# A change to a kernel

A Trainium2 kernel in raw Bass. Each change is traced through the code before it is run; then its result is given, and at the end why.

## The inputs

From the reference program:

~~~python
kernel_name = 'mk_sandwich_d2_jaxref_r8_f7cb27'
~~~

The reference program's inputs, by name, type and shape:

~~~text
L0_attn_x: float32 [16, 512, 128]
L0_attn_ln_g: float32 [128]
L0_attn_ln_b: float32 [128]
L0_attn_W_hidden: float32 [128, 512]
L0_attn_b_hidden: float32 [512]
L0_attn_W_qk: float32 [128, 128]
L0_attn_b_qk: float32 [128]
L0_attn_os_gamma: float32 [2, 128]
L0_attn_os_beta: float32 [2, 128]
L0_attn_W_out: float32 [256, 128]
L0_attn_b_out: float32 [128]
L0_ffn_W_r: float32 [128, 128]
L0_ffn_W_k: float32 [128, 128]
L0_ffn_W_v: float32 [128, 128]
L0_ffn_mu_r: float32 [128]
L0_ffn_mu_k: float32 [128]
L1_attn_Wq: float32 [128, 128]
L1_attn_Wk: float32 [128, 128]
L1_attn_Wv: float32 [128, 128]
L1_attn_Wo: float32 [128, 128]
L1_ffn_gamma_x: float32 [128]
L1_ffn_gamma_slot: float32 [128]
L1_ffn_slot_embeds: float32 [8, 64, 128]
L1_ffn_w1: float32 [128, 512]
L1_ffn_w2: float32 [512, 128]
~~~

## The kernel

This version passes the check below. Parts that the changes do not touch are left out, as marked.

~~~python
from contextlib import ExitStack
import numpy as np
import concourse.bass as bass
from concourse import mybir
from concourse.alu_op_type import AluOpType as ALU
F32 = mybir.dt.float32
BF16 = mybir.dt.bfloat16
ACT = mybir.ActivationFunctionType
AXX = mybir.AxisListType.X
P = 128
B = 16
N = 512
T = N // P
D = 128
HID = 256
NH, DH = 16, 8
HH = NH // 2
E_T = 512
FF = 512
# ... lines 20 to 26 left out
def live(b):
    return not isinstance(b, int) or 0 <= b < B
def upto(engine, sem, value):
    if not isinstance(value, int) or value > 0:
        engine.wait_ge(sem, value)
# ... lines 32 to 39 left out
def qk_rows(turned=False):
    half, d, h = np.meshgrid(np.arange(2), np.arange(DH), np.arange(HH), indexing="ij")
    d = (d + DH // 2) % DH if turned else d
    return ((half * HH + h) * DH + d).reshape(-1)
def constants():
# ... lines 45 to 48 left out
    tables = {
        "ident": np.eye(P),
# ... lines 51 to 57 left out
class Core:
    def __init__(self, nc, ctx, dram):
        self.nc, self.ctx, self.dram = nc, ctx, dram
        self.x = self.sb("x", [P, B, T, D])
        self.ps = ctx.enter_context(nc.psum_tensor("ps", [P, 8, N], F32))
        self.ident = self.sb("ident", [P, P])
        self.ident_bf = self.sb("ident_bf", [P, P], BF16)
# ... lines 65 to 67 left out
    def sb(self, name, shape, dtype=F32):
        return self.ctx.enter_context(self.nc.sbuf_tensor(name, shape, dtype))
    def sem(self, name):
        return self.ctx.enter_context(self.nc.semaphore(name))
# ... lines 72 to 78 stand in the diff
        handle = self.nc.alloc_semaphore(name=f"{self.prefix}_{name}")
        self.sems.append(handle)
        return handle
    def free_semaphores(self):
        self.nc.clear_and_free_semaphores(self.sems)
        self.nc.all_engine_barrier()
class Stats:
    def __init__(self, layer, name, with_shift=False):
        self.stats = layer.sb(f"{name}_stats", [P, T, 6])
        self.moments = layer.sb(f"{name}_moments", [P, T, 2])
        self.shifted = layer.sb(f"{name}_shifted", [P, T])
# ... lines 90 to 107 left out
        last = nc.vector.bn_aggr(st.moments[:, t, :], st.stats[:, t, :])
# ... lines 109 to 117 left out
def take_shift(core, pool, st, b):
    nc = core.nc
    nc.gpsimd.tensor_tensor(st.minus_mean[:, :], st.moments[:, :, 0], core.minus_one[:, :],
                            ALU.mult).then_inc(st.shifted_done, 1)
    pool.wait_ge(st.shifted_done, 2 * b + 2)
    pool.wait_ge(st.rstd_done, b + 1)
    nc.gpsimd.tensor_tensor(st.shift[:, :], st.minus_mean[:, :], st.rstd[:, :],
                            ALU.mult).then_inc(st.shift_done, 1)
def normalize_act(nc, st, dst, src):
    for t in range(T):
        last = nc.scalar.activation(dst(t), src(t), ACT.Identity, bias=st.shift[:, t:t + 1],
                                    scale=st.rstd[:, t:t + 1])
# ... lines 130 to 132 left out
        last = nc.vector.tensor_scalar(dst(t), src(t), st.moments[:, t, 0:1], st.rstd[:, t:t + 1],
                                       ALU.subtract, ALU.mult)
    return last
def set_up(core):
    nc, dram = core.nc, core.dram
    with ExitStack() as ctx:
        L = Layer(core, "setup", ctx)
        loaded = L.sem("loaded")
        with nc.Block() as block:
            @block.sync
            def _(sp):
                sp.dma_start(core.ident[:, :], dram["ident"]).then_inc(loaded, 16)
# ... lines 145 to 151 left out
def gated_attention(core):
    nc, dram, x, ps = core.nc, core.dram, core.x, core.ps
    with ExitStack() as ctx:
        L = Layer(core, "gau", ctx)
# ... lines 156 to 187 left out
        out_mm, y_ok, z_ok, x_ok = L.sem("out_mm"), L.sem("y_ok"), L.sem("z_ok"), L.sem("x_ok")
        BK_NT, BK_VALUE, BK_GATE, BK_SCORE = 0, 1, 3, 5
        BK_QK, BK_ATTN, BK_OUT = 0, 5, 7
# ... lines 191 to 202 left out
        with nc.Block() as block:
# ... lines 204 to 216 left out
            def _(dve):
                dve.wait_ge(weights_in, W_IN)
                def step(s, u):
                    g, f, gu, fu = s + 2, s + 1, u, 1 - u
# ... lines 221 to 223 left out
                    if live(s):
                        for i, (kt, bank, at) in enumerate(SCORES):
                            dve.wait_ge(score_mm, 3 * s + bank + 1)
# ... lines 227 to 250 left out
                    if live(s):
                        dve.wait_ge(gate_ok, s + 1)
                        upto(dve, out_mm, s)
                        for j in range(2):
                            dve.wait_ge(attn_mm, 2 * s + j + 1)
                            nc.vector.tensor_tensor(gatedT[:, j, :], ps[:, BK_ATTN + j, :], gateT[:, u, j, :],
                                                    ALU.mult).then_inc(gated_ok, 1)
# ... lines 258 to 261 left out
                    if live(s):
                        dve.wait_ge(out_mm, s + 1)
                        dve.wait_ge(a_bias_ok, s + 1)
                        upto(dve, z_ok, s)
                        nc.vector.tensor_tensor(y[:, :, :], ps[:, BK_OUT, :].rearrange("p (t d) -> p t d", t=T),
                                                a_bias[:, u, :, :], ALU.add).then_inc(y_ok, 1)
                        dve.wait_ge(y_ok, s + 1)
# ... lines 269 to 274 left out
            def _(pool):
                pool.wait_ge(weights_in, W_IN)
                def step(s, u):
                    g, f, gu, fu = s + 2, s + 1, u, 1 - u
# ... lines 279 to 287 left out
                    if live(f):
                        pool.wait_ge(qk_act_ok, f + 1)
                        upto(pool, score_mm, 3 * f)
                        nc.gpsimd.tensor_tensor(q_aff[:, :], qk_act[:, :], os_gamma[:, 0:1].broadcast_to([P, N]),
                                                ALU.mult).then_inc(q_aff_ok, 1)
# ... lines 293 to 297 left out
                        nc.gpsimd.tensor_scalar(kT[:, :], qk_act[:, :], os_gamma[:, 1:2], os_beta[:, 1:2],
                                                ALU.mult, ALU.add).then_inc(qk_ok, 1)
# ... lines 300 to 306 left out
            def _(act):
                act.wait_ge(weights_in, W_IN)
                def step(s, u):
                    f, fu = s + 1, 1 - u
                    if live(f):
                        act.wait_ge(nT_mm, f + 1)
                        nc.scalar.activation(nT[:, :], ps[:, BK_NT, :], ACT.Identity, bias=ln_b,
                                             scale=ln_g).then_inc(nT_ok, 1)
                    if live(s):
                        upto(act, attn_mm, 2 * s)
                        for bank, w in ((0, N), (1, N), (2, width(2))):
                            act.wait_ge(relu_ok, 3 * s + bank + 1)
                            nc.scalar.activation(prob[:, bank, 0:w], relu[:, bank, 0:w],
                                                 ACT.Square).then_inc(prob_ok, 1)
                    if live(f):
                        act.wait_ge(value_pre_ok, f + 1)
                        upto(act, attn_mm, 2 * (f - 1))
                        nc.scalar.activation(value[:, fu, :, :], value_pre[:, :, :], ACT.Silu).then_inc(value_ok, 1)
                        upto(act, gated_ok, 2 * (f - 1))
                        act.wait_ge(gate_mm, f + 1)
                        for j in range(2):
                            last = nc.scalar.activation(gateT[:, fu, j, :], ps[:, BK_GATE + j, :], ACT.Silu,
                                                        bias=b_gate[:, j:j + 1])
                        last.then_inc(gate_ok, 1)
                        act.wait_ge(qk_mm, f + 1)
                        upto(act, qk_ok, f)
                        nc.scalar.activation(qk_act[:, :], ps[:, BK_QK, :], ACT.Silu,
                                             bias=b_qk).then_inc(qk_act_ok, 1)
                run_steps(act, step, -2, 1, 13, B)
            @block.tensor
            def _(pe):
                pe.wait_ge(weights_in, W_IN)
                def step(s, u):
                    f, fu = s + 1, 1 - u
# ... lines 341 to 346 left out
                    if live(s):
                        pe.wait_ge(qk_ok, s + 1)
                        upto(pe, y_ok, s)
                        for kt, bank, at in SCORES:
                            last = nc.tensor.matmul(ps[:, BK_SCORE + bank, at:at + width(kt)],
# ... lines 352 to 361 left out
                    if live(s):
                        pe.wait_ge(value_ok, s + 1)
                        pe.wait_ge(prob_ok, 3 * s + 3)
                        for j in range(2):
                            for i, (kt, bank, at) in enumerate(SCORES):
                                last = nc.tensor.matmul(ps[:, BK_ATTN + j, kt * P:N],
                                                        value[:, u, kt, j * P:j * P + P],
                                                        prob[:, bank, at:at + width(kt)], start=i == 0, stop=i == T - 1)
# ... lines 370 to 378 left out
                    if live(s):
                        pe.wait_ge(gated_ok, 2 * s + 2)
                        for t in range(T):
                            for j in range(2):
                                last = nc.tensor.matmul(ps[:, BK_OUT, t * D:t * D + D],
                                                        gatedT[:, j, t * P:t * P + P], w_out[:, j, :],
# ... lines 385 to 390 stand in the diff
        L = Layer(core, "mix", ctx)
        w_r, w_k, w_v = L.sb("w_r", [P, D]), L.sb("w_k", [P, D]), L.sb("w_v", [P, D])
        mu = L.sb("mu", [P, 2])
# ... lines 394 to 407 left out
        out_mm, y_ok, z_ok, x_ok = L.sem("out_mm"), L.sem("y_ok"), L.sem("z_ok"), L.sem("x_ok")
# ... lines 409 to 412 left out
        with nc.Block() as block:
# ... lines 414 to 418 left out
            def _(dve):
                nc.vector.memset(aT[:, 0:1], 0.0).then_inc(zero_ok, 1)
                def step(s, u):
                    m, g = s + 4, s + 2
                    if live(g):
                        dve.wait_ge(aT_ok, g + 1)
                        upto(dve, mixed_ok, 2 * g)
                        nc.vector.tensor_tensor(step_aT[:, :], aT[:, 1:1 + N], aT[:, 0:N],
                                                ALU.subtract).then_inc(step_ok, 1)
                        dve.wait_ge(step_ok, g + 1)
                        upto(dve, k_mm, g)
                        nc.vector.scalar_tensor_tensor(mixed_k[:, :], step_aT[:, :], mu_k, aT[:, 0:N],
                                                       ALU.mult, ALU.add).then_inc(mixed_ok, 1)
                        upto(dve, r_mm, g)
                        nc.vector.scalar_tensor_tensor(mixed_r[:, :], step_aT[:, :], mu_r, aT[:, 0:N],
                                                       ALU.mult, ALU.add).then_inc(mixed_ok, 1)
# ... lines 435 to 437 left out
                    if live(s):
                        dve.wait_ge(out_mm, s + 1)
                        dve.wait_ge(r_ok, s + 1)
                        upto(dve, z_ok, s - 1)
                        nc.vector.tensor_tensor(y[:, u, :, :], ps[:, BK_OUT, :].rearrange("p (t d) -> p t d", t=T),
                                                r[:, u, :, :], ALU.mult).then_inc(y_ok, 1)
                        dve.wait_ge(y_ok, s + 1)
# ... lines 445 to 453 left out
                def step(s, u):
                    h, p, done = s + 3, s - 1, s - 2
                    if live(h):
                        upto(pool, a_ok, h)
                        take_rstd(core, pool, ln_x, h)
                        take_shift(core, pool, ln_x, h)
                    if live(p):
                        upto(pool, z_ok, p)
                        take_rstd(core, pool, ln_y, p)
                        take_shift(core, pool, ln_y, p)
                    if live(done):
                        pool.wait_ge(z_ok, done + 1)
                        pool.sem_inc(core.tick, 1)
                        nc.gpsimd.tensor_tensor(x[:, done, :, :], x[:, done, :, :], z[:, :, :],
                                                ALU.add).then_inc(x_ok, 1)
                run_steps(pool, step, -3, 3, 11, B + 2)
            @block.scalar
            def _(act):
                def step(s, u):
# ... lines 473 to 478 left out
                    if live(g):
                        act.wait_ge(aT_mm, g + 1)
                        upto(act, mixed_ok, 2 * g)
                        nc.scalar.copy(aT[:, 1:1 + N], ps[:, BK_AT, :]).then_inc(aT_ok, 1)
# ... lines 483 to 500 left out
            def _(pe):
                def step(s, u):
                    h, f = s + 3, s + 1
                    if live(f):
                        pe.wait_ge(mixed_ok, 2 * f + 1)
                        upto(pe, relu_ok, f)
                        nc.tensor.matmul(ps[:, BK_K, :], w_k[:, :], mixed_k[:, :], start=True,
                                         stop=True).then_inc(k_mm, 1)
                        pe.wait_ge(mixed_ok, 2 * f + 2)
                        upto(pe, r_ok, f)
                        for t in range(T):
                            last = nc.tensor.matmul(ps[:, BK_R, t * D:t * D + D], mixed_r[:, t * P:t * P + P],
                                                    w_r[:, :], start=True, stop=True)
                        last.then_inc(r_mm, 1)
                    if live(s):
                        pe.wait_ge(k_act_ok, s + 1)
                        upto(pe, y_ok, s)
                        for t in range(T):
                            last = nc.tensor.matmul(ps[:, BK_OUT, t * D:t * D + D], k_act[:, t * P:t * P + P],
                                                    w_v[:, :], start=True, stop=True)
                        last.then_inc(out_mm, 1)
                    if live(h):
                        pe.wait_ge(a_ok, h + 1)
                        upto(pe, aT_ok, h)
                        for t in range(T):
                            last = nc.tensor.transpose(ps[:, BK_AT, t * P:t * P + P], a[:, t, :], core.ident[:, :])
                        last.then_inc(aT_mm, 1)
# ... lines 528 to 532 left out
SLOTS = 20
# ... lines 534 to 541 left out
    earlier = [(name, b) for b, name in uses[:at] if live(b)]
    return earlier[-1] if earlier else None
def top_unit_parts(n, i):
    half, j = divmod(n, SLOTS // 2)
# ... lines 546 to 553 left out
def causal_attention(core):
    nc, dram, x, ps = core.nc, core.dram, core.x, core.ps
    with ExitStack() as ctx:
        L = Layer(core, "att", ctx)
# ... lines 558 to 567 left out
        ones = L.sb("ones", [2, N], BF16)
        v = L.sb("v", [P, 2, T, NH, 32])
        top = L.sb("top", [P, T, NH])
        top_parts = L.sb("top_parts", [P, 2, T, 2, HH], BF16)
        top_row = L.sb("top_row", [2 * HH, N], BF16)
# ... lines 573 to 586 left out
        top_mm, top_ok, hi_ok, parts_ok = L.sem("top_mm"), L.sem("top_ok"), L.sem("hi_ok"), L.sem("parts_ok")
        row_mm, row_ok, row_in = L.sem("row_mm"), L.sem("row_ok"), L.sem("row_in")
# ... lines 589 to 591 left out
        o_T_mm, o_T_ok, out_mm, y_ok, z_ok, x_ok = (L.sem("o_T_mm"), L.sem("o_T_ok"), L.sem("out_mm"), L.sem("y_ok"),
                                                    L.sem("z_ok"), L.sem("x_ok"))
        BK_SCORE, BK_TOP, BK_ATTN, BK_SHARED = 0, 2, 6, 7
# ... lines 595 to 604 left out
        with nc.Block() as block:
# ... lines 606 to 619 left out
                def step(s, u):
                    g, m = s + 2, s + 1
                    if live(s):
                        load_top_row(s, 1, u)
                        sp.wait_ge(score_mm, SLOTS * (2 * s + 1))
                    if live(g):
                        load_stacks(g, 0, u)
                    if live(m):
                        load_top_row(m, 0, 1 - u)
                    if live(g):
                        if live(s):
                            sp.wait_ge(score_mm, SLOTS * (2 * s + 2))
                        load_stacks(g, 1, u)
# ... lines 633 to 748 left out
                def step(s, u):
                    l, g, p = s + 3, s + 2, s - 1
                    for n in range(SLOTS):
                        if live(s):
                            keep_causal(s, n)
                        if live(g):
                            for w, slot in ((0, 5), (1, 10)):
                                if n == slot:
                                    add_rotated(g, w)
                                if n == slot + 1:
                                    take_rest(g, w, 0)
                                if n == slot + 3:
                                    take_rest(g, w, 1)
                        if live(p) and n == 12:
                            take_rstd(core, pool, ln_y, p)
                        if live(p) and n == 16:
                            pool.wait_ge(z_ok, p + 1)
                            pool.sem_inc(core.tick, 1)
                            nc.gpsimd.tensor_tensor(x[:, p, :, :], x[:, p, :, :], z[:, :, :],
                                                    ALU.add).then_inc(x_ok, 1)
                        if live(l) and n == 14:
                            take_rstd(core, pool, ln_x, l)
# ... lines 771 to 775 left out
            def _(act):
# ... lines 777 to 802 left out
                def step(s, u):
                    g, m, p = s + 2, s + 1, s - 1
                    for n in range(SLOTS):
# ... lines 806 to 818 left out
                        if live(p) and n == 5:
                            act.wait_ge(o_T_mm, p + 1)
                            upto(act, out_mm, p)
                            nc.scalar.copy(o_T[:, :], shared).then_inc(o_T_ok, 1)
# ... lines 823 to 825 left out
                        if live(p) and n == 7:
                            act.wait_ge(out_mm, p + 1)
                            upto(act, z_ok, p)
                            nc.scalar.copy(y[:, :, :], shared_td).then_inc(y_ok, 1)
# ... lines 830 to 838 left out
            def _(pe):
# ... lines 840 to 853 left out
                def top_unit(m, n, i, u):
                    if n % (SLOTS // 2) == 0 and i == 0:
                        pe.wait_ge(stack_in[n // (SLOTS // 2)], STACK_IN * (m + 1))
                    if i == 0:
                        upto(pe, top_ok, SLOTS * m + n - 1)
                    bank = ps[:, BK_TOP + n % 2 * 2 + i, :]
                    parts, (mask_at, masks) = top_unit_parts(n, i)
                    for j, (qt, head, c) in enumerate(parts):
                        nc.tensor.matmul(bank[:, c:c + (qt + 1) * P], q_stack[0:KS, u, head, qt * P:qt * P + P],
                                         k_stack[0:KS, u, head, 0:(qt + 1) * P], start=j == 0, stop=False,
                                         skip_group_check=True)
                    if masks == 1:
                        out = bank[:, mask_at:mask_at + P]
                    else:
                        stride = P if mask_at == 2 * P else 2 * P
                        out = bank.rearrange("p (i c) -> p i c", c=P)[:, mask_at // P::stride // P, :]
                    last = nc.tensor.matmul(out, core.ident_bf[:, :], future_bf[:, 0:masks, :], start=False,
                                            stop=True, skip_group_check=True)
                    if i == 1:
                        last.then_inc(top_mm, 1)
# ... lines 874 to 891 left out
                def use_shared(s, task):
# ... lines 893 to 898 left out
                    elif name in ("top_early", "top_late"):
                        pe.wait_ge(row_ok, 2 * b + 1 + (name == "top_late"))
# ... lines 901 to 907 left out
                    elif name == "out":
                        pe.wait_ge(y_ok, b + 1)
# ... lines 910 to 917 left out
                def top_rows(b, half):
                    pe.wait_ge(parts_ok, 2 * b + half + 1)
# ... lines 920 to 922 left out
                    last.then_inc(row_mm, 1)
                def step(s, u):
                    g, m, p = s + 2, s + 1, s - 1
                    for n in range(SLOTS):
# ... lines 927 to 942 left out
                        for slot, task, ahead in SHARED:
# ... lines 944 to 968 left out
                            elif task.startswith("natural"):
                                natural(s, int(task[-1]))
                            elif task == "oT":
                                pe.wait_ge(o_ok, GROUPS * p + GROUPS)
                                for t in range(T):
                                    last = nc.tensor.transpose(shared_td[:, t, :], o[:, t, :, :].rearrange(
                                        "p h d -> p (h d)"), core.ident[:, :])
                                last.then_inc(o_T_mm, 1)
                            elif task == "out":
# ... lines 978 to 981 left out
                                last.then_inc(out_mm, 1)
# ... lines 983 to 990 left out
def soft_mixture(core):
    nc, dram, x, ps = core.nc, core.dram, core.x, core.ps
    with ExitStack() as ctx:
        L = Layer(core, "moe", ctx)
        w1, w2 = L.sb("w1", [P, FF]), L.sb("w2", [P, FF // P, D])
# ... lines 996 to 998 left out
        slotT, slotT_bf = L.sb("slotT", [P, E_T]), L.sb("slotT_bf", [P, E_T], BF16)
        ones = L.sb("ones", [2, P], BF16)
        a, unit = L.sb("a", [P, T, D]), L.sb("unit", [P, T, D])
# ... lines 1002 to 1010 stand in the diff
        slot_out = L.sb("slot_out", [P, T, D + 1])
        y_rsum, y, z = L.sb("y_rsum", [P, T]), L.sb("y", [P, T, D]), L.sb("z", [P, T, D])
        ln_x, rms, ln_y = Stats(L, "ln_x"), Stats(L, "rms"), Stats(L, "ln_y")
        weights_in, made = L.sem("weights_in"), L.sem("made")
        a_ok, mean_sq_ok, rrms_ok, unit_ok = L.sem("a_ok"), L.sem("mean_sq_ok"), L.sem("rrms_ok"), L.sem("unit_ok")
        token_ok, tokenT_mm, tokenT_ok, tokenT_bf_ok = (L.sem("token_ok"), L.sem("tokenT_mm"), L.sem("tokenT_ok"),
# ... lines 1017 to 1023 stand in the diff
        slot_out_mm, slot_out_ok = L.sem("slot_out_mm"), L.sem("slot_out_ok")
# ... lines 1025 to 1031 stand in the diff
        def wide_sums(bank):
            return ps[:, BK_WIDE + bank, 0:2 * (D + 1)].rearrange("p (t c) -> p t c", t=2)[:, :, D]
        w_loads = [(w1[:, :], dram["w1"]), (w2[:, :, :], dram["w2"].rearrange("(j p) d -> p j d", p=P)),
                   (gamma_row[:, :], dram["gamma_x"].partition_broadcast(P)),
# ... lines 1036 to 1039 left out
        def take_rrms(pool, k):
            pool.wait_ge(rms.moments_done, k + 1)
            nc.gpsimd.tensor_tensor(mean_sq[:, :], rms.moments[:, :, 0], rms.moments[:, :, 0],
                                    ALU.mult).then_inc(mean_sq_ok, 1)
# ... lines 1044 to 1053 left out
        with nc.Block() as block:
# ... lines 1055 to 1059 left out
            def _(dve):
                nc.vector.memset(ones[:, :], 1.0)
                nc.vector.memset(token[:, :, :, D:D + 1], 1.0)
                nc.vector.memset(slot_out[:, :, D:D + 1], 1.0)
# ... lines 1064 to 1066 left out
                for t in range(T):
                    last = nc.vector.scalar_tensor_tensor(slot_n[:, t, :], slot_raw[:, t, :], rrms[:, t:t + 1],
                                                          gamma_slot_row[:, :], ALU.mult, ALU.mult)
                last.then_inc(made, 1)
                dve.wait_ge(made, 2)
                nc.vector.tensor_copy(slotT[:, :], ps[:, 0, :]).then_inc(made, 1)
                dve.wait_ge(made, 3)
                nc.vector.tensor_copy(slotT_bf[:, :], slotT[:, :])
# ... lines 1075 to 1078 left out
            def _(pe):
                pe.wait_ge(made, 1)
                for t in range(T):
                    last = nc.tensor.transpose(ps[:, 0, t * P:t * P + P], slot_n[:, t, :], core.ident[:, :])
                last.then_inc(made, 1)
# ... lines 1084 to 1134 stand in the diff
                        upto(dve, tokenT_mm, g)
                        for t in range(T):
# ... lines 1137 to 1156 stand in the diff
                        normalize(nc, ln_y, lambda t: z[:, t, :], lambda t: y[:, t, :]).then_inc(z_ok, 1)
                run_steps(dve, step, -2, 1, 13, B)
            @block.gpsimd
            def _(pool):
                def step(s, u):
# ... lines 1162 to 1168 stand in the diff
                    if live(g):
                        take_rstd(core, pool, ln_x, g)
                        take_rrms(pool, g + 1)
                    if live(s):
                        take_rstd(core, pool, ln_y, s)
                        pool.wait_ge(z_ok, s + 1)
                        pool.sem_inc(core.tick, 1)
                        nc.gpsimd.tensor_tensor(x[:, s, :, :], x[:, s, :, :], z[:, :, :], ALU.add).then_inc(x_ok, 1)
# ... lines 1177 to 1184 left out
            @block.scalar
            def _(act):
                def step(s, u):
# ... lines 1188 to 1306 stand in the diff
        core = Core(nc, ctx, dram)
        core.tick = core.sem("tick")
        set_up(core)
# ... lines 1310 to 1342 left out
~~~

## The check

Each version is built for the chip and then run in the instruction-level simulator with its race detector on. The run must end, and the outputs must be finite and agree with the reference within bounds. A version can fail by a data race, a semaphore race, a deadlock, NaN or inf, wrong values, a read of memory that it has not written, or a refusal by the build. The simulator fills memory that was never written with NaN and refuses most reads of bytes that still belong to an earlier tile. The race detector takes semaphore waits and drains, with what follows from them, as order. Queue order serves between TensorE's matmuls and transposes, except in the row-tile case below; on another engine it does not order a compute instruction's write after an earlier compute instruction's read, whatever the distance. It also counts as data races, when nothing orders them, two engines on one PSUM bank and 32-partition quadrant, reads included; two matmuls from different row tiles of one tiling mode into one bank and quadrant; and two Pool instructions in which different Q7 cores both read or both write the same 16 partitions, the cores being counted from each operand's start partition. A wait on an engine's compute instruction covers its earlier compute instructions. Most reads of SBUF or PSUM bytes last written under another tensor's name are refused, padding included.

## Change 1, to the kernel above

~~~diff
--- before.py
+++ after.py
@@ -72,7 +72,6 @@
 class Layer:
     def __init__(self, core, prefix, ctx):
         self.nc, self.prefix, self.ctx, self.sems = core.nc, prefix, ctx, []
-        ctx.callback(self.free_semaphores)
     def sb(self, name, shape, dtype=F32):
         return self.ctx.enter_context(self.nc.sbuf_tensor(f"{self.prefix}_{name}", shape, dtype))
     def sem(self, name):
@@ -385,6 +384,7 @@
                                                         start=j == 0, stop=j == 1)
                         last.then_inc(out_mm, 1)
                 run_steps(pe, step, -2, 1, 13, B)
+        L.free_semaphores()
 def channel_mix(core):
     nc, dram, x, ps = core.nc, core.dram, core.x, core.ps
     with ExitStack() as ctx:
@@ -1002,9 +1002,10 @@
         mean_sq, mean_sq_sum, rrms = L.sb("mean_sq", [P, T]), L.sb("mean_sq_sum", [P, T]), L.sb("rrms", [P, T])
         token = L.sb("token", [P, 2, T, D + 1])
         tokenT, tokenT_bf = L.sb("tokenT", [P, 2, N]), L.sb("tokenT_bf", [P, N], BF16)
-        top = L.sb("top", [P, 2 * T])
-        top_parts = L.sb("top_parts", [P, 2 * T, 2], BF16)
-        top_row = L.sb("top_row", [2, 2, 2 * T, P], BF16)
+        top = L.sb("top", [P, 2, 2 * T])
+        top_parts = L.sb("top_parts", [P, T, 2], BF16)
+        top_row = L.sb("top_row", [2, 2, T, P], BF16)
+        shifted = L.sb("shifted", [P, 2, E_T])
         weight = L.sb("weight", [P, 2 * T, N])
         slot_rsum, slot_in = L.sb("slot_rsum", [P, T]), L.sb("slot_in", [P, T, D])
         slot_inT, hiddenT = L.sb("slot_inT", [P, E_T]), L.sb("hiddenT", [P, FF // P, E_T])
@@ -1017,7 +1018,9 @@
                                                         L.sem("tokenT_bf_ok"))
         top_mm, top_ok, hi_ok, parts_ok = L.sem("top_mm"), L.sem("top_ok"), L.sem("hi_ok"), L.sem("parts_ok")
         row_mm, row_ok = L.sem("row_mm"), L.sem("row_ok")
-        logit_mm, weight_ok = L.sem("logit_mm"), L.sem("weight_ok")
+        logit_mm, shifted_ok, rank_mm, weight_ok = (L.sem("logit_mm"), L.sem("shifted_ok"), L.sem("rank_mm"),
+                                                    L.sem("weight_ok"))
+        turned_mm, combine_ok = L.sem("turned_mm"), L.sem("combine_ok")
         slot_mm, slot_rsum_ok, slot_ok = L.sem("slot_mm"), L.sem("slot_rsum_ok"), L.sem("slot_ok")
         slotT_mm, slotT_ok = L.sem("slotT_mm"), L.sem("slotT_ok")
         hidden_mm, hidden_ok = L.sem("hidden_mm"), L.sem("hidden_ok")
@@ -1025,7 +1028,7 @@
         out_mm, y_rsum_ok, y_ok, z_ok, x_ok = (L.sem("out_mm"), L.sem("y_rsum_ok"), L.sem("y_ok"), L.sem("z_ok"),
                                                L.sem("x_ok"))
         stored = L.sem("stored")
-        BK_T, BK_TOP, BK_ROW, BK_LOGIT, BK_WIDE = 0, 1, 3, 4, 6
+        BK_T, BK_TURNED, BK_TOP, BK_ROW, BK_LOGIT, BK_WIDE = 0, 1, 2, 3, 4, 6
         row_ps = ps[:, BK_ROW, :].bitcast(BF16)
         def wide(t):
             return ps[:, BK_WIDE + t // 2, t % 2 * (D + 1):t % 2 * (D + 1) + D + 1]
@@ -1084,51 +1087,57 @@
         with nc.Block() as block:
             @block.vector
             def _(dve):
-                def top_unit(f, i):
+                def top_unit(f, fu, i):
                     dve.wait_ge(top_mm, 8 * f + i + 1)
-                    nc.vector.reduce_max(top[:, i:i + 1], ps[:, BK_TOP + i % 2, :], AXX).then_inc(top_ok, 1)
-                def step(s, u):
-                    g, f = s + 2, s + 1
-                    if live(f):
-                        dve.wait_ge(tokenT_ok, f + 1)
-                        nc.vector.tensor_copy(tokenT_bf[:, :], tokenT[:, 1 - u, :]).then_inc(tokenT_bf_ok, 1)
+                    nc.vector.reduce_max(top[:, fu, i:i + 1], ps[:, BK_TOP, :], AXX).then_inc(top_ok, 1)
+                def step(s, u):
+                    g, f, fu = s + 2, s + 1, 1 - u
                     if live(g):
                         take_moments(core, dve, ln_x, lambda t: x[:, g, t, :], g)
-                    if live(f):
-                        top_unit(f, 0)
-                        top_unit(f, 1)
+                    for i in range(T):
+                        if live(s):
+                            dve.wait_ge(logit_mm, 4 * s + i + 1)
+                            if i == 0:
+                                dve.wait_ge(top_ok, 8 * s + 8)
+                            upto(dve, turned_mm, 4 * s + i - 1)
+                            nc.vector.tensor_scalar(shifted[:, i % 2, :], ps[:, BK_LOGIT + i % 2, :],
+                                                    top[:, u, T + i:T + i + 1], None,
+                                                    ALU.subtract).then_inc(shifted_ok, 1)
+                        if live(f) and i == 0:
+                            dve.wait_ge(tokenT_ok, f + 1)
+                            nc.vector.tensor_copy(tokenT_bf[:, :], tokenT[:, fu, :]).then_inc(tokenT_bf_ok, 1)
+                        if live(f) and i:
+                            top_unit(f, fu, i - 1)
+                    if live(f):
+                        top_unit(f, fu, 3)
+                        dve.wait_ge(top_ok, 8 * f + 4)
+                        upto(dve, row_mm, f)
+                        nc.vector.tensor_scalar(top_parts[:, :, 0], top[:, fu, 0:T], -1.0, None,
+                                                ALU.mult).then_inc(hi_ok, 1)
+                        dve.wait_ge(hi_ok, f + 1)
+                        nc.vector.scalar_tensor_tensor(top_parts[:, :, 1], top[:, fu, 0:T], -1.0, top_parts[:, :, 0],
+                                                       ALU.mult, ALU.subtract).then_inc(parts_ok, 1)
                     if live(g):
                         dve.wait_ge(ln_x.rstd_done, g + 1)
                         normalize(nc, ln_x, lambda t: a[:, t, :], lambda t: x[:, g, t, :]).then_inc(a_ok, 1)
-                    if live(f):
-                        top_unit(f, 2)
-                        top_unit(f, 3)
-                    if live(s):
-                        dve.wait_ge(slot_mm, s + 1)
+                    if live(s):
                         for j in range(2):
-                            last = nc.vector.reciprocal(slot_rsum[:, 2 * j:2 * j + 2], wide_sums(j))
-                        last.then_inc(slot_rsum_ok, 1)
-                        dve.wait_ge(slot_rsum_ok, s + 1)
-                        for t in range(T):
-                            last = nc.vector.tensor_scalar(slot_in[:, t, :], wide(t)[:, 0:D], slot_rsum[:, t:t + 1],
-                                                           None, ALU.mult)
-                        last.then_inc(slot_ok, 1)
-                    if live(f):
-                        top_unit(f, 4)
-                        top_unit(f, 5)
+                            dve.wait_ge(slot_mm, 2 * s + j + 1)
+                            nc.vector.reciprocal(slot_rsum[:, 2 * j:2 * j + 2], wide_sums(j)).then_inc(slot_rsum_ok, 1)
+                            dve.wait_ge(slot_rsum_ok, 2 * s + j + 1)
+                            for t in (2 * j, 2 * j + 1):
+                                last = nc.vector.tensor_scalar(slot_in[:, t, :], wide(t)[:, 0:D],
+                                                               slot_rsum[:, t:t + 1], None, ALU.mult)
+                            last.then_inc(slot_ok, 1)
+                    if live(f):
+                        top_unit(f, fu, 4)
+                        top_unit(f, fu, 5)
                     if live(g):
                         dve.wait_ge(a_ok, g + 1)
                         take_moments(core, dve, rms, lambda t: a[:, t, :], g + 1)
                     if live(f):
-                        top_unit(f, 6)
-                        top_unit(f, 7)
-                        dve.wait_ge(top_ok, 8 * f + 8)
-                        upto(dve, row_mm, f)
-                        nc.vector.tensor_scalar(top_parts[:, :, 0], top[:, :], -1.0, None,
-                                                ALU.mult).then_inc(hi_ok, 1)
-                        dve.wait_ge(hi_ok, f + 1)
-                        nc.vector.scalar_tensor_tensor(top_parts[:, :, 1], top[:, :], -1.0, top_parts[:, :, 0],
-                                                       ALU.mult, ALU.subtract).then_inc(parts_ok, 1)
+                        top_unit(f, fu, 6)
+                        top_unit(f, fu, 7)
                     if live(g):
                         dve.wait_ge(rrms_ok, g + 2)
                         upto(dve, token_ok, g)
@@ -1137,20 +1146,21 @@
                             last = nc.vector.tensor_scalar(unit[:, t, :], a[:, t, :], rrms[:, t:t + 1], None, ALU.mult)
                         last.then_inc(unit_ok, 1)
                     if live(s):
-                        dve.wait_ge(slot_out_mm, s + 1)
-                        upto(dve, out_mm, s)
-                        nc.vector.tensor_copy(slot_out[:, :, 0:D], ps[:, BK_T, :].rearrange(
-                            "p (t d) -> p t d", t=T)).then_inc(slot_out_ok, 1)
-                        dve.wait_ge(out_mm, s + 1)
+                        upto(dve, out_mm, 2 * s)
                         for j in range(2):
-                            last = nc.vector.reciprocal(y_rsum[:, 2 * j:2 * j + 2], wide_sums(j))
-                        last.then_inc(y_rsum_ok, 1)
-                        dve.wait_ge(y_rsum_ok, s + 1)
-                        for t in range(T):
-                            last = nc.vector.tensor_scalar(y[:, t, :], wide(t)[:, 0:D], y_rsum[:, t:t + 1],
-                                                           None, ALU.mult)
-                        last.then_inc(y_ok, 1)
-                        dve.wait_ge(y_ok, s + 1)
+                            dve.wait_ge(slot_out_mm, 2 * s + j + 1)
+                            nc.vector.tensor_copy(slot_out[:, 2 * j:2 * j + 2, 0:D],
+                                                  ps[:, BK_T + j, 0:2 * D].rearrange(
+                                                      "p (t d) -> p t d", t=2)).then_inc(slot_out_ok, 1)
+                        for j in range(2):
+                            dve.wait_ge(out_mm, 2 * s + j + 1)
+                            nc.vector.reciprocal(y_rsum[:, 2 * j:2 * j + 2], wide_sums(j)).then_inc(y_rsum_ok, 1)
+                            dve.wait_ge(y_rsum_ok, 2 * s + j + 1)
+                            for t in (2 * j, 2 * j + 1):
+                                last = nc.vector.tensor_scalar(y[:, t, :], wide(t)[:, 0:D], y_rsum[:, t:t + 1],
+                                                               None, ALU.mult)
+                            last.then_inc(y_ok, 1)
+                        dve.wait_ge(y_ok, 2 * s + 2)
                         take_moments(core, dve, ln_y, lambda t: y[:, t, :], s)
                         dve.wait_ge(ln_y.rstd_done, s + 1)
                         upto(dve, x_ok, s)
@@ -1162,7 +1172,7 @@
                     g, f = s + 2, s + 1
                     if live(f):
                         pool.wait_ge(unit_ok, f + 1)
-                        upto(pool, slot_mm, f - 1)
+                        upto(pool, slot_mm, 2 * (f - 1))
                         nc.gpsimd.tensor_tensor(token[:, 1 - u, :, 0:D], unit[:, :, :],
                                                 gamma_row[:, :].unsqueeze(1).broadcast_to([P, T, D]),
                                                 ALU.mult).then_inc(token_ok, 1)
@@ -1188,119 +1198,149 @@
                     f = s + 1
                     if live(f):
                         act.wait_ge(tokenT_mm, f + 1)
-                        upto(act, logit_mm, 8 * (f - 1))
+                        upto(act, logit_mm, 4 * (f - 1))
                         nc.scalar.activation(tokenT[:, 1 - u, :], ps[:, BK_T, :], ACT.Copy,
                                              scale=gamma[:, 0:1]).then_inc(tokenT_ok, 1)
                     if live(s):
-                        for i in range(2 * T):
-                            act.wait_ge(logit_mm, 8 * s + i + 1)
-                            if i % T == 0:
-                                upto(act, slot_mm if i == 0 else out_mm, s)
+                        for i in range(T):
+                            act.wait_ge(rank_mm, 4 * s + i + 1)
+                            if i == 0:
+                                upto(act, slot_mm, 2 * s)
                             nc.scalar.activation(weight[:, i, :], ps[:, BK_LOGIT + i % 2, :],
                                                  ACT.Exp).then_inc(weight_ok, 1)
-                        act.wait_ge(slotT_mm, s + 1)
+                            act.wait_ge(turned_mm, 4 * s + i + 1)
+                            if i == 0:
+                                upto(act, out_mm, 2 * s)
+                            nc.scalar.activation(weight[:, T:2 * T, i * P:i * P + P],
+                                                 ps[:, BK_TURNED, :].rearrange("p (e c) -> p e c", e=T),
+                                                 ACT.Exp).then_inc(combine_ok, 1)
                         upto(act, hidden_mm, 4 * s)
-                        nc.scalar.copy(slot_inT[:, :], ps[:, BK_T, :]).then_inc(slotT_ok, 1)
-                        upto(act, slot_out_mm, s)
+                        for j in range(2):
+                            act.wait_ge(slotT_mm, 2 * s + j + 1)
+                            nc.scalar.copy(slot_inT[:, 2 * j * P:2 * (j + 1) * P],
+                                           ps[:, BK_T + j, 0:2 * P]).then_inc(slotT_ok, 1)
+                        upto(act, slot_out_mm, 2 * s)
                         for j in range(FF // P):
                             act.wait_ge(hidden_mm, 4 * s + j + 1)
                             nc.scalar.activation(hiddenT[:, j, :], ps[:, BK_LOGIT + j % 2, :],
                                                  ACT.Gelu).then_inc(hidden_ok, 1)
                     if live(f):
                         act.wait_ge(row_mm, f + 1)
-                        upto(act, logit_mm, 8 * (f - 1))
-                        nc.scalar.copy(top_row[:, 1 - u, :, :], row_ps[0:2, :].rearrange(
-                            "r (i p) -> r i p", i=2 * T)).then_inc(row_ok, 1)
+                        upto(act, rank_mm, 4 * (f - 1))
+                        nc.scalar.copy(top_row[:, 1 - u, :, :], row_ps[0:2, 0:E_T].rearrange(
+                            "r (i p) -> r i p", i=T)).then_inc(row_ok, 1)
                 run_steps(act, step, -2, 1, 13, B)
             @block.tensor
             def _(pe):
                 def top_unit(f, i):
-                    upto(pe, top_ok, 8 * f + i - 1)
-                    lhs, rhs = (tokenT_bf, slotT_bf) if i < T else (slotT_bf, tokenT_bf)
+                    upto(pe, top_ok, 8 * f + i)
+                    lhs, rhs = (slotT_bf, tokenT_bf) if i < T else (tokenT_bf, slotT_bf)
                     c = i % T * P
-                    nc.tensor.matmul(ps[:, BK_TOP + i % 2, :], lhs[:, c:c + P], rhs[:, :], start=True,
+                    nc.tensor.matmul(ps[:, BK_TOP, :], lhs[:, c:c + P], rhs[:, :], start=True,
                                      stop=True).then_inc(top_mm, 1)
-                def logits(s, u, half):
-                    for i in range(half * T, half * T + T):
-                        if i >= 2:
-                            pe.wait_ge(weight_ok, 8 * s + i - 1)
-                        c = i % T * P
-                        bank = ps[:, BK_LOGIT + i % 2, :]
-                        rows = top_row[:, u, T - half * T:2 * T - half * T, :]
-                        nc.tensor.matmul(bank, ones[:, :], rows, start=True, stop=False)
-                        lhs, rhs = (tokenT[:, u, :], slotT) if half == 0 else (slotT, tokenT[:, u, :])
-                        nc.tensor.matmul(bank, lhs[:, c:c + P], rhs[:, :], start=False,
-                                         stop=True).then_inc(logit_mm, 1)
+                def logits(s, u, i):
+                    if i >= 2:
+                        pe.wait_ge(weight_ok, 4 * s + i - 1)
+                    nc.tensor.matmul(ps[:, BK_LOGIT + i % 2, :], tokenT[:, u, i * P:i * P + P], slotT[:, :],
+                                     start=True, stop=False, skip_group_check=True).then_inc(logit_mm, 1)
+                def finish_logits(s, u, i):
+                    pe.wait_ge(shifted_ok, 4 * s + i + 1)
+                    nc.tensor.matmul(ps[:, BK_LOGIT + i % 2, :], ones[:, :], top_row[:, u, :, :], start=False,
+                                     stop=True, skip_group_check=True).then_inc(rank_mm, 1)
+                    upto(pe, combine_ok, 4 * s + i)
+                    for e in range(T):
+                        last = nc.tensor.transpose(ps[:, BK_TURNED, e * P:e * P + P],
+                                                   shifted[:, i % 2, e * P:e * P + P], core.ident[:, :])
+                    last.then_inc(turned_mm, 1)
                 def step(s, u):
                     f = s + 1
                     if live(f):
                         pe.wait_ge(unit_ok, f + 1)
-                        upto(pe, slot_out_ok, f - 1)
+                        upto(pe, slot_out_ok, 2 * (f - 1))
                         for t in range(T):
                             last = nc.tensor.transpose(ps[:, BK_T, t * P:t * P + P], unit[:, t, :], core.ident[:, :])
                         last.then_inc(tokenT_mm, 1)
                     if live(s):
-                        pe.wait_ge(row_ok, s + 1)
                         upto(pe, hidden_ok, 4 * s)
                         logits(s, u, 0)
-                    if live(f):
+                        pe.wait_ge(row_ok, s + 1)
+                        for i in range(1, T):
+                            logits(s, u, i)
+                            finish_logits(s, u, i - 1)
+                            if i == 1 and live(f):
+                                pe.wait_ge(tokenT_bf_ok, f + 1)
+                            if live(f):
+                                top_unit(f, i - 1)
+                        if live(f):
+                            top_unit(f, 3)
+                        finish_logits(s, u, 3)
+                    elif live(f):
                         pe.wait_ge(tokenT_bf_ok, f + 1)
-                        top_unit(f, 0)
-                        top_unit(f, 1)
-                    if live(s):
-                        logits(s, u, 1)
-                    if live(f):
-                        top_unit(f, 2)
-                        top_unit(f, 3)
-                    if live(s):
-                        pe.wait_ge(weight_ok, 8 * s + 4)
+                        for i in range(T):
+                            top_unit(f, i)
+                    if live(f):
+                        pe.wait_ge(parts_ok, f + 1)
+                        upto(pe, row_ok, f)
+                        for i in range(T):
+                            last = nc.tensor.transpose(row_ps[0:2, i * P:i * P + P], top_parts[:, i, :],
+                                                       core.ident_bf[:, :])
+                        last.then_inc(row_mm, 1)
+                    if live(s):
+                        pe.wait_ge(weight_ok, 4 * s + 4)
                         pe.wait_ge(token_ok, s + 1)
-                        upto(pe, y_ok, s)
+                        upto(pe, y_ok, 2 * s)
                         for e in range(T):
                             for t in range(T):
                                 last = nc.tensor.matmul(wide(e), weight[:, t, e * P:e * P + P], token[:, u, t, :],
                                                         start=t == 0, stop=t == T - 1)
-                        last.then_inc(slot_mm, 1)
+                            if e % 2:
+                                last.then_inc(slot_mm, 1)
                     if live(f):
                         top_unit(f, 4)
+                    if live(s):
+                        for e in range(T):
+                            if e == 2 and live(f):
+                                top_unit(f, 5)
+                            if e % 2 == 0:
+                                pe.wait_ge(slot_ok, 2 * s + e // 2 + 1)
+                            if e == 2:
+                                pe.wait_ge(combine_ok, 4 * s + 4)
+                            last = nc.tensor.transpose(ps[:, BK_T + e // 2, e % 2 * P:e % 2 * P + P], slot_in[:, e, :],
+                                                       core.ident[:, :])
+                            if e % 2:
+                                last.then_inc(slotT_mm, 1)
+                    elif live(f):
                         top_unit(f, 5)
-                    if live(s):
-                        pe.wait_ge(slot_ok, s + 1)
-                        for e in range(T):
-                            last = nc.tensor.transpose(ps[:, BK_T, e * P:e * P + P], slot_in[:, e, :],
-                                                       core.ident[:, :])
-                        last.then_inc(slotT_mm, 1)
                     if live(f):
                         top_unit(f, 6)
-                        top_unit(f, 7)
-                    if live(s):
-                        pe.wait_ge(slotT_ok, s + 1)
+                    if live(s):
+                        pe.wait_ge(slotT_ok, 2 * s + 2)
                         for j in range(FF // P):
-                            pe.wait_ge(weight_ok, 8 * s + 8)
                             if j >= 2:
                                 pe.wait_ge(hidden_ok, 4 * s + j - 1)
                             nc.tensor.matmul(ps[:, BK_LOGIT + j % 2, :], w1[:, j * P:j * P + P], slot_inT[:, :],
                                              start=True, stop=True).then_inc(hidden_mm, 1)
-                    if live(f):
-                        pe.wait_ge(parts_ok, f + 1)
-                        upto(pe, row_ok, f)
-                        for i in range(2 * T):
-                            last = nc.tensor.transpose(row_ps[0:2, i * P:i * P + P], top_parts[:, i, :],
-                                                       core.ident_bf[:, :])
-                        last.then_inc(row_mm, 1)
-                    if live(s):
-                        pe.wait_ge(hidden_ok, 4 * s + 4)
+                            if j == 1 and live(f):
+                                top_unit(f, 7)
+                    elif live(f):
+                        top_unit(f, 7)
+                    if live(s):
                         for e in range(T):
                             for j in range(FF // P):
-                                last = nc.tensor.matmul(ps[:, BK_T, e * D:e * D + D], hiddenT[:, j, e * P:e * P + P],
-                                                        w2[:, j, :], start=j == 0, stop=j == FF // P - 1)
-                        last.then_inc(slot_out_mm, 1)
-                        pe.wait_ge(slot_out_ok, s + 1)
+                                if e == 0:
+                                    pe.wait_ge(hidden_ok, 4 * s + j + 1)
+                                last = nc.tensor.matmul(ps[:, BK_T + e // 2, e % 2 * D:e % 2 * D + D],
+                                                        hiddenT[:, j, e * P:e * P + P], w2[:, j, :], start=j == 0, stop=j == FF // P - 1)
+                            if e % 2:
+                                last.then_inc(slot_out_mm, 1)
                         for t in range(T):
                             for e in range(T):
+                                if t == 0 and e % 2 == 0:
+                                    pe.wait_ge(slot_out_ok, 2 * s + e // 2 + 1)
                                 last = nc.tensor.matmul(wide(t), weight[:, T + e, t * P:t * P + P],
                                                         slot_out[:, e, :], start=e == 0, stop=e == T - 1)
-                        last.then_inc(out_mm, 1)
+                            if t % 2:
+                                last.then_inc(out_mm, 1)
                 run_steps(pe, step, -2, 1, 13, B)
 def build(nc, dram):
     with ExitStack() as ctx:
~~~

### Trace

1. The hunks in order.
 - `Layer.__init__` drops `ctx.callback(self.free_semaphores)`. Clearing and barrier no longer follow every layer.
 - `gated_attention` ends with `L.free_semaphores()` inside its ExitStack.
 - Moe buffers: `top` [P,2,8], `top_parts` [P,4,2], `top_row` [2,2,4,128] bf16, new `shifted` [P,2,512] fp32.
 - Semaphores: new `shifted_ok`, `rank_mm`, `turned_mm`, `combine_ok`.
 - Banks: T 0, TURNED 1, TOP 2, ROW 3, LOGIT 4-5, WIDE 6-7. `BK_T + j` also uses bank 1.
 - Vector: reordered; shifts logits by the token maximum; slot, slot_out and output work in halves.
 - Pool: `slot_mm` threshold becomes 2(f-1).
 - Scalar: four exps for `weight[:, 0:T]`, four for `weight[:, T:2T]` from bank 1, halves for `slot_inT`.
 - Tensor: one top bank, one logits pass, a later rank matmul, transposes of `shifted`, split waits.

2. Does losing the per-layer barrier leave layers unordered? In the passing code `clear_and_free_semaphores` ran straight after `nc.Block()` exit, with no barrier before it. Moe's first Block also ends with `tensor_copy(slotT_bf...)` without an increment, and its printed reader is PE in the second Block. The clear needs Block exit to order the engines; the copy does not, since PE waits `tokenT_bf_ok`, which a later Vector copy increments, before it reads `slotT_bf`. In gau the clear follows Block exit and `all_engine_barrier` follows the clear, so later reuse of those numbers is ordered. Layers that do not free keep distinct numbers.

3. Do the semaphores still fit? Moe prints 37 plus those of three Stats, near 50. Mix and attention are partly left out, so the total cannot be formed. The Trainium skill ("Trainium Architecture — The Big Picture") gives 256 per core. With gau freed, three layers of this size look to fit, though the builder's reserve is unseen.

4. Do the values keep their meaning? `top_unit` i<4 uses `slotT_bf` as lhs, so `top[:, fu, 0:T]` is each slot's maximum; i>=4 gives each token's. `logits` puts tokens on partitions and slots along the free axis. `shifted` subtracts `top[:, u, T+i]`, the token maximum. `finish_logits` adds `top_row`, minus the slot maximum in two bf16 parts, the right shift for dispatch. The transpose puts slots on partitions, block e, with the tokens of tile i as columns; ACT writes `weight[:, T:2T, i*P:i*P+P]`. The output reads `weight[:, T + e, t*P:...]`, which agrees.

5. Does the accumulation survive the mid-group read? For i=0, bank 4 gets start=True, DVE reads it, PE waits `shifted_ok` 4s+1, then start=False adds. The matmuls between go to banks 5, 2 and 1. A start clears bits only in its own bank, and the PSUM page allows a synchronised read of a partial sum. Both calls carry `skip_group_check=True`. The sum is kept.

6. Middle trip s=5, u=1, f=6, for a cycle. PE: L0 (logit_mm 21), `row_ok` 6 from step 4, L1 (22), F0 needs `shifted_ok` 21. DVE gives that on logit_mm 21 and its own `top_ok` 48. PE then waits `tokenT_bf_ok` 7; DVE copies after shifted0 and `tokenT_ok` 7, which ACT does first in its step. top0. L2 needs `weight_ok` 21, which rests on F0. F1 needs `shifted_ok` 22 and `combine_ok` 21, which rest on L1 and T0. top1 needs `top_ok` 49: DVE does top0 after shifted1. L3 needs `weight_ok` 22. F2 needs shifted2, which DVE issues before top1. top2 needs top1 drained. top3 needs `top_ok` 51, behind shifted3, which needs logit_mm 24 (L3, issued) and turned_mm 22 (T1, issued). F3 follows. No cycle.

7. The rest of that trip. `parts_ok` 7 needs `top_ok` 52. PE transposes rows, waits `weight_ok` 24, emits slot_mm 11 and 12, issues top4 on `top_ok` 52, transposes e=0,1 on `slot_ok` 11. top5 needs `top_ok` 53; DVE reaches top4 after both slot halves, whose slot_mm is already given. top6 needs 54, met by top5. top7 sits after hidden j=1 and needs 55; DVE gives it after `a_ok` and rms moments, which do not wait on hidden work in the printed lines. hidden_ok then feeds slot_out_mm 11, 12; DVE copies; out_mm 11, 12 close it.

8. Ends. s=-1: PE takes the `elif` arms, tops 0-3, rows, 4, 5, 6, 7; DVE takes the same eight, `top_ok` reaching 8. s=0,i=0: `turned_mm` threshold -1 is skipped. s=15: f=16 is dead, top_ok 128 is already reached, and no top unit is issued on either side. Counts match.

9. Bank 1 has three users. Can T0 of step s overwrite slot_out not yet copied? With live(f), PE waits `slot_out_ok` 2s. At s=15 that wait vanishes, but step 14 ended with `pe.wait_ge(slot_out_ok, 2 * s + e // 2 + 1)` at e=2, value 30. Slot transposes into bank 1 wait `combine_ok` 4s+4. slot_out matmuls follow `slotT_ok` 2s+2. Each use is ordered.

10. Other banks. Bank 0: ACT's tokenT read is before `tokenT_ok`, DVE's copy, then `tokenT_bf_ok`, which PE waited. Bank 2 is rewritten on `top_ok` 8f+i. Banks 4 and 5: L2 and L3 wait `weight_ok`, hidden waits 4s+4, and the next L0 waits `hidden_ok` 4s. Bank 6 is read by DVE while PE fills 7; output matmuls come after `slot_ok` 2s+2, and the next slot matmuls after `y_ok` 2s. Bank 0 is copied while PE writes bank 1. No shared bank at once.

11. SBUF reuse. `shifted[:, i%2]` waits turned_mm 4s+i-1, exactly the transpose of i-2. `top[:, fu]` rewritten at s was read by shifted at s-1; PE waited `shifted_ok` 4s before later top_mm, which DVE waits. `top_parts` waits `row_mm` f; `top_row[:, 1-u]` waits rank_mm 4s, covering the reader s-1. `tokenT[:, 1-u]` waits logit_mm 4s, and its bf16 copy was seen by PE earlier. `token` waits slot_mm 2s. The two halves of `weight` wait slot_mm 2s and out_mm 2s.

12. `take_moments(ln_x)` now precedes the `tokenT_ok` wait. Could it overwrite moments that normalize of the prior step still reads? DVE waited `a_ok` itself after that normalize, which covers it. For `y`, the waited `y_rsum_ok` reciprocal is later than the previous normalize and covers its reads.

13. Legality and space. Transposes are fp32 to fp32 with the fp32 identity; row transposes write 128-element even bf16 runs; tensor_scalar has one PSUM input and an SBUF scalar. Growth is about 2 KiB, beside roughly 90 KiB.

14. No fault stands. The riskiest access is the turned transpose into bank 1 at s=15, closed by the e=2 `slot_out_ok` wait of step 14. What remains is semaphore supply and the open group. The forecast is that it passes.

Verdict before the run: it passes the check (chance of passing: 83 in 100).

### Result

The version passed the check.

## Why change 1 passed

A near version failed with a data race:

~~~text
PsumBankConflict: PSUM bank conflict (core 0): PE WRITE(ps) and the earlier Activation READ(ps) both use PSUM bank 0, partitions 0-31, and nothing orders them: the earlier instruction is Activation instruction #1196 and engine PE is only synchronized with Activation instructions through #1194.
Prior Instruction I-11016 : ACT TensorCopy wait:S[moe_slotT_mm]>=1 out=[dt.float32@moe_slot_inT_set:[[512, 128], [1, 256]]] in=[dt.float32@ps_set:[[4096, 128], [1, 256]]]  update:S[moe_slotT_ok]++1
[cut]
~~~

From that version to this one:

~~~diff
--- before.py
+++ after.py
@@ -1029,5 +1029,5 @@
                                                L.sem("x_ok"))
         stored = L.sem("stored")
-        BK_T, BK_TOP, BK_TURNED, BK_ROW, BK_LOGIT, BK_WIDE = 0, 1, 2, 3, 4, 6
+        BK_T, BK_TURNED, BK_TOP, BK_ROW, BK_LOGIT, BK_WIDE = 0, 1, 2, 3, 4, 6
         row_ps = ps[:, BK_ROW, :].bitcast(BF16)
         def wide(t):
@@ -1151,5 +1151,5 @@
                             dve.wait_ge(slot_out_mm, 2 * s + j + 1)
                             nc.vector.tensor_copy(slot_out[:, 2 * j:2 * j + 2, 0:D],
-                                                  ps[:, BK_T, 2 * j * D:2 * (j + 1) * D].rearrange(
+                                                  ps[:, BK_T + j, 0:2 * D].rearrange(
                                                       "p (t d) -> p t d", t=2)).then_inc(slot_out_ok, 1)
                         for j in range(2):
@@ -1219,5 +1219,5 @@
                             act.wait_ge(slotT_mm, 2 * s + j + 1)
                             nc.scalar.copy(slot_inT[:, 2 * j * P:2 * (j + 1) * P],
-                                           ps[:, BK_T, 2 * j * P:2 * (j + 1) * P]).then_inc(slotT_ok, 1)
+                                           ps[:, BK_T + j, 0:2 * P]).then_inc(slotT_ok, 1)
                         upto(act, slot_out_mm, 2 * s)
                         for j in range(FF // P):
@@ -1304,5 +1304,7 @@
                             if e % 2 == 0:
                                 pe.wait_ge(slot_ok, 2 * s + e // 2 + 1)
-                            last = nc.tensor.transpose(ps[:, BK_T, e * P:e * P + P], slot_in[:, e, :],
+                            if e == 2:
+                                pe.wait_ge(combine_ok, 4 * s + 4)
+                            last = nc.tensor.transpose(ps[:, BK_T + e // 2, e % 2 * P:e % 2 * P + P], slot_in[:, e, :],
                                                        core.ident[:, :])
                             if e % 2:
@@ -1328,9 +1330,8 @@
                                 if e == 0:
                                     pe.wait_ge(hidden_ok, 4 * s + j + 1)
-                                last = nc.tensor.matmul(ps[:, BK_T, e * D:e * D + D], hiddenT[:, j, e * P:e * P + P],
-                                                        w2[:, j, :], start=j == 0, stop=j == FF // P - 1)
+                                last = nc.tensor.matmul(ps[:, BK_T + e // 2, e % 2 * D:e % 2 * D + D],
+                                                        hiddenT[:, j, e * P:e * P + P], w2[:, j, :], start=j == 0, stop=j == FF // P - 1)
                             if e % 2:
                                 last.then_inc(slot_out_mm, 1)
-                        pe.wait_ge(combine_ok, 4 * s + 4)
                         for t in range(T):
                             for e in range(T):
~~~

The risky change splits work into halves, so TensorE fills the second half while another engine reads the first. After e=1, `last.then_inc(slotT_mm, 1)` releases the Scalar copy of half 0. TensorE then continues towards e=2 and waits only for `top_ok` (in top unit 5, with a live f), `slot_ok` and `combine_ok`, none of which covers that copy.

In the near version all four transposes went to `ps[:, BK_T, e * P:e * P + P]`. The message names the bank 0 read by the copy with `slotT_mm`>=1, Activation #1196, while PE was synchronized only through #1194. The PE write is not named; it is likely the e=2 transpose of step 0. The columns are disjoint, but the check and the PSUM page both count by bank and 32-partition quadrant.

Here `ps[:, BK_T + e // 2, ...]` puts the second half in bank 1, and the copy reads `ps[:, BK_T + j, 0:2 * P]`. Bank 1 is also `BK_TURNED`, which Scalar reads for the combine weights, so `pe.wait_ge(combine_ok, 4 * s + 4)` now stands before e=2. The `slot_out` matmuls and Vector's copy are split the same way. At the next use of bank 1, PE has already waited for `slot_out_ok` through 2s+2.

On a chip. No chip run of this version is shown, and a pass in the simulator leaves that open.

The trace in hindsight. The forecast was right. Steps 9 and 10 decided it: the bank 1 users are ordered, and "Bank 0 is copied while PE writes bank 1" is the split that the near run shows to be needed.

Step 5 is false in "The matmuls between go to banks 5, 2 and 1", said of i=0. Between L0 and F0 only L1 runs, in bank 5. Between L1 and F1 come F0 and L2 in bank 4, the turned transposes in bank 1 and, with a live f, top0 in bank 2. None is in the open group's own bank, so the conclusion stands.

Steps 2 and 3 rested on unseen builder behaviour: the ordering at Block exit and the semaphore supply. The pass settles both for this build and check, along with the doubt about the open group.

To carry over. When a PSUM hand-off is split so that one engine reads the first half while TensorE writes the second in the same 32-partition quadrants, check that the halves lie in different banks, and that every other reader of the newly used bank in those quadrants is waited for before the write.
